# Transformer layer with grouped causal attention and a top-4 expert feed-forward

A Trainium2 kernel in raw Bass, and a series of changes to it. Each change is traced through the code, then its result is given.

The kernel loops over four batches, and inside each batch over four key/value groups with two query pairs `p` and two row halves `c` per group. The tensor engine projects, scores, multiplies by the values and sums. The scalar engine copies and exponentiates, GPSIMD adds the probabilities, and the vector engine does rope steps, row maxima, division, norms and routing. The sync engine moves inputs, weights, the second key copies (`kk[1]`, `kl[1]`) and the result. Small rings of buffers (`score`, `probs`, `block_max`, `roped`, `raw`) are handed over by counting semaphores, several of which start at the ring's size so that the first waits pass. After the groups of a batch come the output projection, norms, a gated layer, an eight-expert layer with top-4 routing and a last gated layer, with `Steps` making the vector engine wait on its own instructions.

## The inputs

The reference program's inputs, by name, type and shape:

~~~text
L0_attn_hidden_states: float32 [4, 1024, 128]
L0_attn_Wq: float32 [128, 1024]
L0_attn_Wk: float32 [128, 256]
L0_attn_Wv: float32 [128, 256]
L0_attn_Wo: float32 [1024, 128]
L0_ffn_lin0_w: float32 [128, 128]
L0_ffn_lin0_b: float32 [128]
L0_ffn_swi1_w1: float32 [128, 128]
L0_ffn_swi1_b1: float32 [128]
L0_ffn_swi1_w2: float32 [128, 128]
L0_ffn_swi1_b2: float32 [128]
L0_ffn_gate_w: float32 [8, 128]
L0_ffn_exp_w1: float32 [8, 128, 128]
L0_ffn_exp_w3: float32 [8, 128, 128]
L0_ffn_exp_w2: float32 [8, 128, 128]
L0_ffn_sh_w1: float32 [128, 256]
L0_ffn_sh_w3: float32 [128, 256]
L0_ffn_sh_w2: float32 [256, 128]
L0_ffn_lin1_w: float32 [128, 128]
L0_ffn_lin1_b: float32 [128]
L0_ffn_swi2_w1: float32 [128, 128]
L0_ffn_swi2_b1: float32 [128]
L0_ffn_swi2_w2: float32 [128, 128]
L0_ffn_swi2_b2: float32 [128]
~~~

## The kernel

This version passes the check below. Parts that the changes do not touch are left out, as marked.

~~~python
from contextlib import ExitStack
import numpy as np
import concourse.bass as bass
from concourse import mybir
F32 = mybir.dt.float32
F32R = mybir.dt.float32r
BF16 = mybir.dt.bfloat16
ALU = mybir.AluOpType
ACT = mybir.ActivationFunctionType
AX_X = mybir.AxisListType.X
B, S, HID = 4, 1024, 128
HKV, D = 4, 64
PAIRS = 2
NP = HKV * PAIRS
TILES = S // 128
HALF = 512
UNITS = 2 * NP
NE, TOPK = 8, 4
FFN_STEPS = NE + 2
EPS = 1e-5
MASKED = -1e30
ROPE_THETA = 10000.0
E_RING, P_RING, M_RING = 3, 6, 2
LAG = 2
PROJ_A, PROJ_B = 4, 2
ROPES_G = PROJ_A + PROJ_B
ROPES_B = ROPES_G * HKV
PROBS_U = (8, 16)
PROBS_P = sum(PROBS_U)
PROBS_G = PAIRS * PROBS_P
PROBS_B = HKV * PROBS_G
SCORES_G = ROPES_G + PROBS_G
SCORES_B = HKV * SCORES_G
assert SCORES_G % E_RING == 0 and PROBS_P % P_RING == 0 and PROBS_P % M_RING == 0
C_ID, C_ONES, C_TIE, C_COS, C_SIN, C_EPS, C_F32 = 0, 128, 192, 256, 256 + S, 256 + 2 * S, 257 + 2 * S
FFN_LOADS = 20
NORMS = 6
SWAP = [i ^ 1 for i in range(32)]
STEPS_B = 2 + 2 * 3 + 2 + 2 * 1 + 1 + 2 * 12 + 2 * 3
C_IDB, C_TRIQ, C_TRIK, C_SEL, C_BF = 0, 128, 256, 384, 384 + NE * 128
def rope_index(b, g, k):
    return b * ROPES_B + g * ROPES_G + k
def score_index(b, g, where, k, last=False):
    ahead = 0 if last else PROJ_A
    first = {0: 0, "A": PROBS_P, 1: PROBS_P + ahead, "B": 2 * PROBS_P + PROJ_A}[where]
    return b * SCORES_B + ROPES_G + g * SCORES_G + first + k
def project_index(b, g, k):
    if isinstance(g, int) and g == 0:
        return b * SCORES_B + k
    return score_index(b, g - 1, "A", k) if k < PROJ_A else score_index(b, g - 1, "B", k - PROJ_A)
def pieces(c):
    out = []
    for h in range(2):
        for i in range(4 * c, 4 * c + 4):
            for kh in range(c + 1):
                out.append((h, i, kh, HALF if kh < c else (i - 4 * c + 1) * 128))
    if c:
        out = [x for h in range(2) for kh in range(2) for x in out if x[0] == h and x[2] == kh]
    return out
EARLY = 4
def piece_plan(c):
    if c == 1:
        plan = [[] for _ in range(8)]
        for n in range(8):
            plan[3 + n // 3 if n < 6 else 5].append((1, 0, n))
        for n in range(EARLY):
            plan[6 + n // 2].append((1, 1, n))
        return plan
    plan = [[] for _ in range(4)]
    for n in range(EARLY, 16):
        plan[(n - EARLY) // 4].append((0, 1, n))
    return plan
def prob_index(b, g, p, c, n):
    return b * PROBS_B + g * PROBS_G + p * PROBS_P + c * PROBS_U[0] + n
def unit_index(b, g, p, c):
    return b * UNITS + g * 4 + p * 2 + c
ROPE_PLAN = {
# ... lines 78 to 83 left out
def build(nc, io, out):
    with ExitStack() as ctx:
        def sb(name, shape, dt=F32):
            return ctx.enter_context(nc.sbuf_tensor(name, shape, dt))
        def bank(name):
            return ctx.enter_context(nc.psum_tensor(name, [128, HALF], F32))
        def sem(name):
            return ctx.enter_context(nc.semaphore(name))
# ... lines 92 to 130 left out
        def ffn_buf(n):
            return attnT[:, n, :].rearrange("p (c t) -> p c t", c=2)
# ... lines 133 to 168 left out
        def groups(eng, body):
            with eng.Fori(0, HKV - 1) as g:
                body(g, False)
            body(HKV - 1, True)
        items = [(k, c) for k in [8, 9] + list(range(NE)) for c in range(2)]
        CB_FIRST = 4
        NI = len(items)
        block = ctx.enter_context(nc.Block())
        @block.sync
        def _(sp):
            x_v = io["x"].rearrange("b (n p) d -> b p n d", p=128)
            out_v = out.rearrange("b (n p) d -> b p n d", p=128)
            sp.dma_start(x_in[:], x_v[0]).then_inc(x_loaded, 16)
            sp.dma_start(cf[:], io["cf"]).then_inc(consts_in, 16)
            sp.dma_start(cb[:], io["cb"]).then_inc(consts_in, 16)
            wr = w_raw[:, 0:HKV * 384].rearrange("p (g n) -> p g n", g=HKV)
            wk = io["wk"].rearrange("p (g d) -> p g d", g=HKV)
            sp.dma_start(wr[:, :, 0:64], wk).then_inc(w_in, 16)
            sp.dma_start(wr[:, :, 64:128], wk).then_inc(w_in, 16)
            sp.dma_start(wr[:, :, 128:384], io["wq"].rearrange("p (g n) -> p g n", g=HKV)).then_inc(w_in, 16)
            sp.dma_start(w_raw[:, HKV * 384:HKV * 384 + 256], io["wv"]).then_inc(w_in, 16)
            loads = [(w_o[:], io["wo"].rearrange("(s p) n -> p s n", p=128)), (w_lin0[:], io["lin0_w"]),
                     (w_lin1[:], io["lin1_w"]), (gate_wT[:], io["gate_wT"])]
# ... lines 192 to 197 left out
            loads += [(biases[:, n:n + 1], io[name].rearrange("(d a) -> d a", a=1)) for n, name in enumerate(
                ("lin0_b", "swi1_b1", "swi1_b2", "lin1_b", "swi2_b1", "swi2_b2"))]
            assert len(loads) == FFN_LOADS
            for dst, src in loads:
                sp.dma_start(dst, src).then_inc(ffn_w_in, 16)
            sp.wait_ge(w_split, 1)
            def move(dst, src):
                return sp.dma_start(dst.bitcast(F32), src.bitcast(F32))
            def copy_keys(b, g):
                sp.wait_ge(rope_low, rope_index(b, g, 2) + 2)
                for dst, src in ((kk[1], kk[0]), (kl[1][0], kl[0][0]), (kl[1][1], kl[0][1])):
                    move(dst[:], src[:]).then_inc(k_copied, 16)
            def batch(b, last):
                sp.wait_ge(score_read, b * SCORES_B + E_RING)
                move(slab_a[:], w_qk[:, :, 0, 0:256]).then_inc(slab_a_in, 16)
                move(slab_b[:], w_qk[:, :, 0, 256:384]).then_inc(slab_b_in, 16)
                sp.wait_ge(v_kept, 4 * b + 4)
                for p in range(2):
                    sp.dma_start(v_g[p][:], v_all[:, :, 0:D]).then_inc(v_in[p], 16)
                copy_keys(b, 0)
                with sp.Fori(0, HKV - 1) as g:
                    nx = g + 1
                    sp.wait_ge(score_full, project_index(b, g, ROPES_G - 1) + 1)
                    for slab, n0, n1, there in ((slab_a, 0, 256, slab_a_in), (slab_b, 256, 384, slab_b_in)):
                        move(slab[:], w_qk[:, :, bass.ds(nx, 1), n0:n1].rearrange("p a o n -> p a (o n)")
                                     ).then_inc(there, 16)
                    for p in range(2):
                        sp.wait_ge(pv_done, prob_index(b, g, p, 0, PROBS_P) + P_RING)
                        sp.dma_start(v_g[p][:], v_all[:, :, bass.ds(nx * D, D)]).then_inc(v_in[p], 16)
                    copy_keys(b, nx)
                sp.wait_ge(mid_done, 2 * b + 2)
                if not last:
                    sp.dma_start(x_in[:], one(x_v, b + 1)).then_inc(x_loaded, 16)
                sp.wait_ge(out_ready, 2 * b + 2)
                sp.dma_start(one(out_v, b), x_mid[:]).then_inc(out_stored, 16)
            def one(v, b):
                return v[bass.ds(b, 1), :, :, :].rearrange("o p n d -> (o p) n d")
            with sp.Fori(0, B - 1) as b:
                batch(b, False)
            batch(B - 1, True)
            sp.wait_ge(out_stored, 16 * B)
        @block.tensor
        def _(pe):
            mm = nc.tensor.matmul
            pe.sem_inc(pv_done, P_RING)
            pe.sem_inc(sum_done, 2)
            def split_product(dst, w, x, done=None):
                mm(dst, w[0], x[0], start=True, stop=False)
                mm(dst, w[1], x[0], start=False, stop=False)
                ins = mm(dst, w[0], x[1], start=False, stop=True)
                if done is not None:
                    ins.then_inc(done, 1)
            def project(b, g, k):
                n, c = k // 2, k % 2
                i = project_index(b, g, k)
                if k in (0, PROJ_A):
                    pe.wait_ge(slab_a_in if k == 0 else slab_b_in, 16 * (b * HKV + g + 1))
                pe.wait_ge(score_read, i + 1)
                w = [slab_a[:, a, n * 128:n * 128 + 128] if k < PROJ_A else slab_b[:, a, :] for a in range(2)]
                x = [xT[:, a, c * HALF:c * HALF + HALF] for a in range(2)]
                split_product(score[k % E_RING][:, :], w, x, score_full)
            def block_scores(b, g, p, c, n):
                h, i, kh, width = pieces(c)[n]
                q = prob_index(b, g, p, c, n)
                if c == 0 and n == 0:
                    pe.wait_ge(rope_low, rope_index(b, g, PROJ_A if p == 0 else ROPES_G) + 2)
                    if p == 1:
                        pe.wait_ge(k_copied, 48 * (b * HKV + g + 1))
                pe.wait_ge(max_read, q + 1)
                dst, whole = block_max[n % M_RING], 256 if width <= 256 else HALF
                diagonal = kh == c
                ins = mm(dst[:, 0:whole], qa[p][h][:, i * 128:i * 128 + 128], kk[p][:, kh * HALF:kh * HALF + whole],
                         start=True, stop=not diagonal)
                if diagonal:
                    ins = mm(dst[:, width - 128:width], identb, tri_q, start=False, stop=True)
                ins.then_inc(max_full, 1)
            def max_rows(b, g, p, c):
                v = unit_index(b, g, p, c)
                pe.wait_ge(max_ready, v + 1)
                pe.wait_ge(recip_done, v + 1)
                for h in range(2):
                    r = 64 * (1 - h)
                    for i in range(4):
                        ins = mm(m_bank[r:r + 2, i * 128:i * 128 + 128], neg_max[:, c, h, i, :], identb,
                                 start=True, stop=True)
                ins.then_inc(max_row, 1)
            def sums(b, g, p, c, last):
                v = unit_index(b, g, p, c)
                pe.wait_ge(p_added, prob_index(b, g, p, c, PROBS_U[c]) + P_RING)
                if not (last and p and c):
                    pe.wait_ge(max_kept, v + 2)
                pe.wait_ge(recip_done, v + 2)
                for h in range(2):
                    ins = mm(m_bank[64 * h:64 * h + 64, :], ones, psums[:, c, h, :], start=True, stop=True)
                ins.then_inc(sum_done, 1)
            def unit(b, g, p, c, last, first_item):
                steps = 4 * (c + 1)
                plan = piece_plan(c)
                v = unit_index(b, g, p, c)
                for j in range(steps + LAG):
                    if j < steps:
                        off = max(0, j - 4 * c) * 128
                        even = off // 256 * 256
                        for h in range(2):
                            k = c * PROBS_U[0] + 2 * j + h
                            if j == 0 and h == 0:
                                pe.wait_ge(max_kept, v + 1)
                            pe.wait_ge(score_read, score_index(b, g, p, k, last) + 1)
                            dst = score[(first_item + k) % E_RING]
                            cols = slice(c * HALF + even, c * HALF + HALF)
                            mm(dst[:, even:], kk[p][:, j * 128:j * 128 + 128], qa[p][h][:, cols], start=True, stop=False)
                            ins = mm(dst[:, even:], kl[p][h][:, j * 128:j * 128 + 128], qb[p][h][:, cols],
                                     start=False, stop=j < 4 * c)
                            if j >= 4 * c:
                                ins = mm(dst[:, off:off + 128], identb, tri_k, start=False, stop=True)
                            ins.then_inc(score_full, 1)
                        for ahead, cc, n in plan[j]:
                            if not ahead:
                                block_scores(b, g, p, cc, n)
                            elif p == 0:
                                block_scores(b, g, 1, cc, n)
                            elif not last:
                                block_scores(b, g + 1, 0, cc, n)
                    if j == 2 and (p, c) != (0, 0):
                        sums(b, g, *((p, 0) if c else (0, 1)), last)
                    if j == steps - 1:
                        if c == 0:
                            max_rows(b, g, p, 1)
                        elif p == 0:
                            max_rows(b, g, 1, 0)
                        elif not last:
                            max_rows(b, g + 1, 0, 0)
                    if j >= LAG:
                        t = j - LAG
                        off = max(0, t - 4 * c) * 128
                        if t == 0:
                            pe.wait_ge(o_kept, v + 1)
                            if c == 0:
                                pe.wait_ge(v_in[p], 16 * (b * HKV + g + 1))
                        for h in range(2):
                            k = c * PROBS_U[0] + 2 * t + h
                            pe.wait_ge(score_read, score_index(b, g, p, k, last) + 1 + E_RING)
                            mm(o_bank[c][64 * h:64 * h + 64, off:], v_g[p][:, t, :], probs[:, k % P_RING, off:],
                               start=(t == 0), stop=(t == steps - 1)).then_inc(pv_done, 1)
            def group(b, g, last):
                for p in range(2):
                    first_item = ROPES_G + p * (PROBS_P + (0 if last else PROJ_A))
                    for c in range(2):
                        unit(b, g, p, c, last, first_item)
                    if not last:
                        for k in (range(PROJ_A) if p == 0 else range(PROJ_A, ROPES_G)):
                            project(b, g + 1, k)
                sums(b, g, 1, 1, last)
            pe.wait_ge(consts_in, 32)
            pe.wait_ge(zeroed, 2)
            with pe.Fori(0, B) as b:
                for t in range(TILES):
                    pe.wait_ge(ln_done, TILES * b + t + 1)
                    ins = nc.tensor.transpose(block_max[t // 4][:, t % 4 * 128:t % 4 * 128 + 128], x_norm[:, t, :], ident)
# ... lines 357 to 374 left out
                groups(pe, lambda g, last: group(b, g, last))
                pe.wait_ge(ffn_w_in, 16 * FFN_LOADS)
                pe.wait_ge(o_kept, UNITS * b + UNITS + 2)
                for t in range(TILES):
                    for s in range(NP):
# ... lines 380 to 404 left out
                for i in range(NI + 2):
                    if i == CB_FIRST - 1:
                        for c in range(2):
                            pe.wait_ge(gate_parts, 2 * b + c + 1)
                            for t in range(4):
                                ins = nc.tensor.transpose(gate_bank[c][:, :].bitcast(BF16)[:, t * 128:t * 128 + 128],
# ... lines 411 to 449 left out
        def _(act):
            A = nc.scalar.activation
            act.sem_inc(score_read, E_RING)
            def keep_raw(b, g, k):
                i, r = project_index(b, g, k), rope_index(b, g, k)
                before = 2 if k < 2 else 6 if k < PROJ_A else 4
                act.wait_ge(score_full, i + 1)
                act.wait_ge(swapped, r - before + 1 + ROPES_G)
                A(raw[:, k % 4, :], score[k % E_RING][:, :], ACT.Copy).then_inc(score_read, 1)
            def keep_high(b, g, k):
                r, c = rope_index(b, g, k), k % 2
                cols = slice(c * HALF, c * HALF + HALF)
                act.wait_ge(rope_sum, r + 1)
                if k < 2:
                    act.wait_ge(k_copied, 48 * (b * HKV + g))
                    A(kk[0][:, cols], roped[:, c, :], ACT.Copy).then_inc(rope_high, 1)
                    return
                p = 0 if k < PROJ_A else 1
                for dst in (qa, qb):
                    for h in range(2):
                        ins = A(dst[p][h][64 * h:64 * h + 64, cols], roped[64 * h:64 * h + 64, c, :], ACT.Copy)
                ins.then_inc(rope_high, 1)
            def keep_max(b, g, p, c):
                v = unit_index(b, g, p, c)
                cols = slice(c * HALF, c * HALF + HALF)
                act.wait_ge(max_row, v + 1)
                A(qb[p][0][64:66, cols], m_bank[64:66, :], ACT.Copy)
                A(qb[p][1][0:2, cols], m_bank[0:2, :], ACT.Copy).then_inc(max_kept, 1)
            def deviations(b, n, first, count):
                act.wait_ge(var_ready, NORMS * b + n + 1)
                A(dev[:, first:first + count], mean_var[:, first:first + count, 1], ACT.Sqrt,
                  bias=cf[:, C_EPS:C_EPS + 1]).then_inc(dev_ready, 1)
            def unit(b, g, p, c, last, first_item):
                steps = 4 * (c + 1)
                for j in range(steps):
                    for stage, k in ROPE_PLAN.get((p, c, j), []):
                        if stage == "low" and not (p == 1 and last):
                            keep_high(b, g + p, k)
                    off = max(0, j - 4 * c) * 128
                    for h in range(2):
                        k = c * PROBS_U[0] + 2 * j + h
                        m = prob_index(b, g, p, 0, k)
                        act.wait_ge(score_full, score_index(b, g, p, k, last) + 1)
                        act.wait_ge(pv_done, m + 1)
                        act.wait_ge(p_added, m + 1)
                        A(probs[:, k % P_RING, off:], score[(first_item + k) % E_RING][:, off:], ACT.Exp,
                          scale=float(D) ** -0.5).then_inc(score_read, 1)
                if c == 0:
                    keep_max(b, g, p, 1)
                elif p == 0:
                    keep_max(b, g, 1, 0)
                elif not last:
                    keep_max(b, g + 1, 0, 0)
            def group(b, g, last):
                for p in range(2):
                    first_item = ROPES_G + p * (PROBS_P + (0 if last else PROJ_A))
                    for c in range(2):
                        unit(b, g, p, c, last, first_item)
                    if not last:
                        for k in (range(PROJ_A) if p == 0 else range(PROJ_A, ROPES_G)):
                            keep_raw(b, g + 1, k)
            act.wait_ge(w_in, 64)
            wr = w_raw[:, 0:HKV * 384].rearrange("p (g n) -> p g n", g=HKV)
            A(w_qk[:, 0, :, :], wr, ACT.Copy)
            A(w_v[:, 0, :], w_raw[:, HKV * 384:HKV * 384 + 256], ACT.Copy).then_inc(w_high, 1)
            act.wait_ge(consts_in, 32)
            with act.Fori(0, B) as b:
                deviations(b, 0, 0, TILES)
                for a in range(2):
                    act.wait_ge(x_turned, 2 * b + a + 1)
                    A(xT[:, 0, a * HALF:a * HALF + HALF], block_max[a][:, :], ACT.Copy).then_inc(x_high, 1)
                for k in range(ROPES_G):
                    if k == PROJ_A:
                        for kh in range(2):
                            keep_high(b, 0, kh)
                    keep_raw(b, 0, k)
                for u in range(4):
                    act.wait_ge(v_proj, 4 * b + u + 1)
                    A(v_all[:, 2 * u:2 * u + 2, :], o_bank[u % 2][:, :].rearrange("p (t n) -> p t n", t=2),
                      ACT.Copy).then_inc(v_kept, 1)
                for k in range(2, PROJ_A):
                    keep_high(b, 0, k)
                keep_max(b, 0, 0, 0)
                groups(act, lambda g, last: group(b, g, last))
                act.wait_ge(ffn_w_in, 16 * FFN_LOADS)
                for a in range(2):
                    deviations(b, 1 + a, 4 * a, 4)
                deviations(b, 3, 0, TILES)
                for c in range(2):
                    act.wait_ge(x2_turned, 2 * b + c + 1)
                    A(x2T[:, c, :], block_max[c][:, :], ACT.Copy).then_inc(x2_kept, 1)
                for c in range(2):
                    act.wait_ge(lin0_done, 2 * b + c + 1)
                    A(hT[:, c, :], score[c][:, :], ACT.Identity, bias=biases[:, 0:1]).then_inc(h_kept, 1)
                for c in range(2):
                    act.wait_ge(swi1_done, 2 * b + c + 1)
                    A(aT[:, c, :], score[c][:, :], ACT.Silu, bias=biases[:, 1:2]).then_inc(a_kept, 1)
                for c in range(2):
                    act.wait_ge(gate_z, 2 * b + c + 1)
                    A(gex[:, c, :, :], gz[:, c, :, :], ACT.Exp).then_inc(gate_exp, 1)
                for i in range(NI):
                    c = items[i][1]
                    if i == CB_FIRST:
                        for cc in range(2):
                            act.wait_ge(gate_turned, 2 * b + cc + 1)
                            A(combT[:, cc, :], gate_bank[cc][:, :].bitcast(BF16)[:, 0:HALF], ACT.Copy).then_inc(comb_kept, 1)
                    act.wait_ge(ex_full, NI * b + i + 1)
                    if i >= 2:
                        act.wait_ge(ex_gu, NI * b + i - 1)
                    A(gT[:, c, :], score[c][:, :], ACT.Silu).then_inc(ex_g, 1)
                for c in range(2):
                    act.wait_ge(ex_y, NI * b + NI - 1 + c)
                    A(yT[:, c, :], o_bank[c][:, :], ACT.Copy).then_inc(y_kept, 1)
                for c in range(2):
                    act.wait_ge(lin1_done, 2 * b + c + 1)
                    A(hT[:, c, :], score[c][:, :], ACT.Identity, bias=biases[:, 3:4]).then_inc(h3_kept, 1)
                for c in range(2):
                    act.wait_ge(swi2_done, 2 * b + c + 1)
                    A(aT[:, c, :], score[c][:, :], ACT.Silu, bias=biases[:, 4:5]).then_inc(a2_kept, 1)
                for c in range(2):
                    deviations(b, 4 + c, 4 * c, 4)
        @block.gpsimd
        def _(pool):
            pool.sem_inc(p_added, P_RING)
            for p in range(2):
                for h in range(2):
                    r = 64 * (1 - h)
                    pool.memset(kl[p][h][:].bitcast(F32), 0.0)
                    ins = pool.memset(qb[p][h][:].bitcast(F32), 0.0)
            ins.then_inc(zeroed, 1)
            pool.wait_ge(zeroed, 1)
            for p in range(2):
                for h in range(2):
                    r = 64 * (1 - h)
                    ins = pool.memset(kl[p][h][r:r + 2, :].bitcast(F32), 1.0)
            ins.then_inc(zeroed, 1)
            pool.wait_ge(consts_in, 32)
            def turn(b, g, k):
                r, c = rope_index(b, g, k), k % 2
                pool.wait_ge(swapped, r + 1 + ROPES_G)
                pool.tensor_tensor(turned[:, c, :], turned[:, c, :], cf[:, C_SIN + c * HALF:C_SIN + c * HALF + HALF],
                                   ALU.mult).then_inc(sin_done, 1)
            def unit(b, g, p, c, last):
                for j in range(4 * (c + 1)):
                    for stage, k in ROPE_PLAN.get((p, c, j), []):
                        if stage == "turn" and not (p == 1 and last):
                            turn(b, g + p, k)
                    if j == 0:
                        continue
                    off = max(0, j - 4 * c) * 128
                    for h in range(2):
                        k = c * PROBS_U[0] + 2 * j + h
                        m = prob_index(b, g, p, 0, k)
                        dst = psums[:, c, h, off:]
                        pool.wait_ge(score_read, score_index(b, g, p, k, last) + 1 + E_RING)
                        if j == 1:
                            if h == 0:
                                pool.wait_ge(sum_done, unit_index(b, g, p, c) + 1)
                            ins = pool.tensor_tensor(dst, probs[:, (k - 2) % P_RING, off:], probs[:, k % P_RING, off:],
                                                     ALU.add)
                            if off:
                                ins = pool.tensor_copy(psums[:, c, h, 0:off], probs[:, (k - 2) % P_RING, 0:off])
                            ins.then_inc(p_added, 3 if h else 1)
                        else:
                            pool.wait_ge(p_added, m - 1 + P_RING)
                            pool.tensor_tensor(dst, dst, probs[:, k % P_RING, off:], ALU.add).then_inc(p_added, 1)
            def group(b, g, last):
                for p in range(2):
                    for c in range(2):
                        unit(b, g, p, c, last)
            with pool.Fori(0, B) as b:
                for k in range(PROJ_A):
                    turn(b, 0, k)
                groups(pool, lambda g, last: group(b, g, last))
        @block.vector
        def _(dve):
            V = nc.vector
            dve.sem_inc(max_read, M_RING)
            dve.sem_inc(recip_done, 2)
            dve.sem_inc(o_kept, 2)
            dve.sem_inc(swapped, ROPES_G)
            dve.sem_inc(rope_low, 2)
            class Steps:
                def __init__(self, b):
                    self.b, self.base, self.n, self.deviations = b, b * STEPS_B, 0, 0
                def __call__(self, ins):
                    self.n += 1
                    ins.then_inc(ln_step, 1)
                    dve.wait_ge(ln_step, self.base + self.n)
            def statistics(step, src, tiles):
                n = len(tiles)
                for t in tiles:
                    ins = V.bn_stats(stats[:, t, :], src(t))
                step(ins)
                V.memset(unused[:], 0.0)
                for t in tiles:
                    ins = V.bn_aggr(mean_var[:, t, :], stats[:, t, :])
                step.deviations += 1
                ins.then_inc(var_ready, 1)
                dve.wait_ge(dev_ready, NORMS * step.b + step.deviations)
                step(V.reciprocal(rstd[:, tiles[0]:tiles[0] + n], dev[:, tiles[0]:tiles[0] + n]))
            def normalise(dst, src, t):
                return V.tensor_scalar(dst, src, mean_var[:, t, 0:1], rstd[:, t:t + 1], ALU.subtract, ALU.mult)
            def rope_work(b, g, stage, k):
                r, c = rope_index(b, g, k), k % 2
                cols = slice(c * HALF, c * HALF + HALF)
                if stage == "turn":
                    dve.wait_ge(rope_low, r + 1)
                    dve.wait_ge(score_read, project_index(b, g, k) + 1 + E_RING)
                    V.tensor_tensor(roped[:, c, :], raw[:, k % 4, :], cf[:, C_COS + c * HALF:C_COS + c * HALF + HALF],
                                    ALU.mult)
                    V.stream_shuffle(turned[:, c, :], raw[:, k % 4, :], SWAP).then_inc(swapped, 1)
                elif stage == "sum":
                    dve.wait_ge(sin_done, r + 1)
                    dve.wait_ge(swapped, r + 1 + ROPES_G)
                    V.tensor_tensor(roped[:, c, :], roped[:, c, :], turned[:, c, :], ALU.add).then_inc(rope_sum, 1)
                else:
                    dve.wait_ge(rope_high, r + 1)
                    for h in range(2):
# ... lines 669 to 671 left out
                        else:
                            p = 0 if k < PROJ_A else 1
                            ins = V.tensor_tensor(qa[p][h][64 * (1 - h):64 * (1 - h) + 64, cols], roped[half, c, :],
                                                  qb[p][h][half, cols], ALU.subtract)
                    ins.then_inc(rope_low, 1)
            def block_maximum(b, g, p, c, n):
                h, i, kh, width = pieces(c)[n]
                q = prob_index(b, g, p, c, n)
                dve.wait_ge(max_full, q + 1)
                V.reduce_max(maxes[:, c, h, kh, i % 4:i % 4 + 1], block_max[n % M_RING][:, 0:width], AX_X
                             ).then_inc(max_read, 1)
                if n == PROBS_U[c] - 1:
                    negate(b, g, p, c)
# ... lines 685 to 693 left out
                V.tensor_scalar(neg_max[:, c, :, :, 0], top_v, -1.0, None, ALU.mult).then_inc(max_step, 1)
                dve.wait_ge(max_step, m0 + 1)
                V.scalar_tensor_tensor(out=neg_max[:, c, :, :, 1], in0=top_v, scalar=-1.0, in1=neg_max[:, c, :, :, 0],
                                       op0=ALU.mult, op1=ALU.subtract).then_inc(max_ready, 1)
            def divide(b, g, p, c):
                v = unit_index(b, g, p, c)
                dve.wait_ge(o_kept, v + 2)
                dve.wait_ge(sum_done, v + 1 + 2)
                V.reciprocal(recip[:], m_bank[:, :]).then_inc(recip_done, 1)
                dve.wait_ge(recip_done, v + 1 + 2)
                dve.wait_ge(pv_done, prob_index(b, g, p, c, PROBS_U[c]) + P_RING)
                if isinstance(g, int):
                    dst = attnT[:, 2 * g + p, c * HALF:c * HALF + HALF]
                else:
                    dst = attnT[:, bass.ds(2 * g + p, 1), c * HALF:c * HALF + HALF].rearrange("p o t -> p (o t)")
                V.tensor_tensor(dst, o_bank[c][:, :], recip[:], ALU.mult).then_inc(o_kept, 1)
            def unit(b, g, p, c, last):
                plan = piece_plan(c)
                for j in range(4 * (c + 1)):
                    for stage, k in ROPE_PLAN.get((p, c, j), []):
                        if not (p == 1 and last):
                            rope_work(b, g + p, stage, k)
                    for ahead, cc, n in plan[j]:
                        if not ahead:
                            block_maximum(b, g, p, cc, n)
                        elif p == 0:
                            block_maximum(b, g, 1, cc, n)
                        elif not last:
                            block_maximum(b, g + 1, 0, cc, n)
                    if j == 3 and (p, c) != (0, 0):
                        divide(b, g, *((p, 0) if c else (0, 1)))
            def group(b, g, last):
                for p in range(2):
                    for c in range(2):
                        unit(b, g, p, c, last)
                divide(b, g, 1, 1)
            def route(step, b, c):
                ex = gex[:, c, :, :]
                mine = ex.unsqueeze(3).to_broadcast([128, 4, NE, NE])
                other = ex.unsqueeze(2).to_broadcast([128, 4, NE, NE])
                tie = cf[:, C_TIE:C_TIE + 64].rearrange("p (a e j) -> p a e j", a=1, e=NE).to_broadcast([128, 4, NE, NE])
                dve.wait_ge(gate_parts, 2 * b + c)
                dve.wait_ge(gate_exp, 2 * b + c + 1)
                V.tensor_tensor(gcmp, other, mine, ALU.is_gt)
                step(V.tensor_tensor(geq, other, mine, ALU.is_equal))
                step(V.tensor_tensor(geq, geq, tie, ALU.mult))
                step(V.tensor_tensor(gcmp, gcmp, geq, ALU.add))
                step(V.tensor_reduce(grank[:], gcmp, AX_X, ALU.add))
                step(V.scalar_tensor_tensor(out=grank[:], in0=grank[:], scalar=TOPK - 0.5, in1=ex,
                                            op0=ALU.is_lt, op1=ALU.mult))
# ... lines 744 to 746 left out
                for part in range(3):
                    cols = slice(part * NE, part * NE + NE)
                    ins = V.tensor_copy(gpart[:, c, :, cols], grank[:])
                    if part < 2:
                        step(ins)
                        step(V.tensor_tensor(grank[:], grank[:], gpart[:, c, :, cols], ALU.subtract))
                ins.then_inc(gate_parts, 1)
            dve.wait_ge(w_high, 1)
            wr = w_raw[:, 0:HKV * 384].rearrange("p (g n) -> p g n", g=HKV)
            V.tensor_tensor(w_qk[:, 1, :, :], wr, w_qk[:, 0, :, :], ALU.subtract)
            V.tensor_tensor(w_v[:, 1, :], w_raw[:, HKV * 384:HKV * 384 + 256], w_v[:, 0, :], ALU.subtract).then_inc(w_split, 1)
            dve.wait_ge(zeroed, 2)
            dve.wait_ge(consts_in, 32)
            with dve.Fori(0, B) as b:
# ... lines 761 to 772 left out
                            rope_work(b, 0, stage, k)
                for n in range(PROBS_U[0]):
                    block_maximum(b, 0, 0, 0, n)
                for n in range(EARLY):
                    block_maximum(b, 0, 0, 1, n)
                groups(dve, lambda g, last: group(b, g, last))
                dve.wait_ge(out_stored, 16 * b)
                for a in range(2):
                    tiles = list(range(4 * a, 4 * a + 4))
                    dve.wait_ge(wo_done, 2 * b + a + 1)
                    src = lambda t: o_bank[t // 4][:, t % 4 * 128:t % 4 * 128 + 128]
                    statistics(step, src, tiles)
                    for t in tiles:
                        ins = normalise(x_mid[:, t, :], src(t), t)
                    step(ins)
                    V.tensor_tensor(x_mid[:, 4 * a:4 * a + 4, :], x_mid[:, 4 * a:4 * a + 4, :], x_in[:, 4 * a:4 * a + 4, :],
                                    ALU.add).then_inc(mid_step, 1)
                dve.wait_ge(mid_step, 2 * b + 2)
                statistics(step, lambda t: x_mid[:, t, :], list(range(TILES)))
                for t in range(TILES):
                    ins = normalise(x_norm[:, t, :], x_mid[:, t, :], t)
                ins.then_inc(mid_done, 2)
                for c in range(2):
                    dve.wait_ge(a_kept, 2 * b + c + 1)
                    V.scalar_tensor_tensor(out=h1T[:, c, :], in0=block_max[c][:, :], scalar=biases[:, 2:3], in1=aT[:, c, :],
                                           op0=ALU.add, op1=ALU.mult).then_inc(h1_kept, 1)
                for c in range(2):
                    dve.wait_ge(gate_z, 2 * b + c)
                    dve.wait_ge(gate_done, 2 * b + c + 1)
                    lg = gate_bank[c][:, 0:4 * NE].rearrange("p (t e) -> p t e", e=NE)
                    step(V.tensor_reduce(gsum[:], lg, AX_X, ALU.max))
                    V.tensor_tensor(gz[:, c, :, :], lg, gsum[:].unsqueeze(2).to_broadcast([128, 4, NE]),
                                    ALU.subtract).then_inc(gate_z, 1)
                step(V.memset(psums[:, 0, 0, :], 0.0))
                for i in range(NI):
                    k, c = items[i]
# ... lines 809 to 818 left out
                for c in range(2):
                    dve.wait_ge(a2_kept, 2 * b + c + 1)
                    V.scalar_tensor_tensor(out=h1T[:, c, :], in0=block_max[c][:, :], scalar=biases[:, 5:6], in1=aT[:, c, :],
                                           op0=ALU.add, op1=ALU.mult).then_inc(hf_kept, 1)
                for c in range(2):
                    tiles = list(range(4 * c, 4 * c + 4))
# ... lines 825 to 830 left out
                    V.tensor_tensor(x_mid[:, 4 * c:4 * c + 4, :], x_mid[:, 4 * c:4 * c + 4, :],
                                    x_norm[:, 4 * c:4 * c + 4, :], ALU.add).then_inc(out_ready, 1)
                assert step.n == STEPS_B, step.n
def constants():
# ... lines 835 to 856 left out
_INS = {"x": "L0_attn_hidden_states", "wq": "L0_attn_Wq", "wk": "L0_attn_Wk", "wv": "L0_attn_Wv", "wo": "L0_attn_Wo"}
# ... lines 858 to 860 left out
def kernel(**inputs):
# ... lines 862 to 869 left out
    io = {n: nc.dram_tensor(f"in_{n}", a.shape, _mybir.dt.from_np(a.dtype), kind="ExternalInput").ap()
          for n, a in arrays.items()}
    out = nc.dram_tensor("out_0", (B, S, HID), F32, kind="ExternalOutput").ap()
# ... lines 873 to 876 left out
~~~

## The check

Each version is built for the chip and then run in the instruction-level simulator with its race detector on. The run must end, and the outputs must be finite and agree with the reference within bounds. A version can fail by a data race (a PSUM bank conflict among them), a semaphore race, a deadlock, NaN or inf, wrong values, a read of memory that it has not written, or a refusal by the build. The simulator fills memory that was never written with NaN and refuses most reads of bytes that still belong to an earlier tile.

## Change 1, to the kernel above

~~~diff
--- before.py
+++ after.py
@@ -177,6 +177,8 @@
         @block.sync
         def _(sp):
             x_v = io["x"].rearrange("b (n p) d -> b p n d", p=128)
+            sp.sem_inc(out_stored, 16)
+            sp.sem_inc(k_copied, 48)
             out_v = out.rearrange("b (n p) d -> b p n d", p=128)
             sp.dma_start(x_in[:], x_v[0]).then_inc(x_loaded, 16)
             sp.dma_start(cf[:], io["cf"]).then_inc(consts_in, 16)
@@ -461,7 +463,7 @@
                 cols = slice(c * HALF, c * HALF + HALF)
                 act.wait_ge(rope_sum, r + 1)
                 if k < 2:
-                    act.wait_ge(k_copied, 48 * (b * HKV + g))
+                    act.wait_ge(k_copied, 48 * (b * HKV + g + 1))
                     A(kk[0][:, cols], roped[:, c, :], ACT.Copy).then_inc(rope_high, 1)
                     return
                 p = 0 if k < PROJ_A else 1
@@ -797,7 +799,8 @@
                     V.scalar_tensor_tensor(out=h1T[:, c, :], in0=block_max[c][:, :], scalar=biases[:, 2:3], in1=aT[:, c, :],
                                            op0=ALU.add, op1=ALU.mult).then_inc(h1_kept, 1)
                 for c in range(2):
-                    dve.wait_ge(gate_z, 2 * b + c)
+                    if c:
+                        dve.wait_ge(gate_z, 2 * b + 1)
                     dve.wait_ge(gate_done, 2 * b + c + 1)
                     lg = gate_bank[c][:, 0:4 * NE].rearrange("p (t e) -> p t e", e=NE)
                     step(V.tensor_reduce(gsum[:], lg, AX_X, ALU.max))
~~~

The change starts `out_stored` at 16 and `k_copied` at 48, raises the `k_copied` threshold in `keep_high` alone, and skips the `gate_z` wait for `c == 0`. Two things are to be checked: whether the unchanged `k_copied` wait in `block_scores` covers the copies into `kk[1]` and `kl[1]`, and whether the unchanged `out_stored` waits cover each finished store from `x_mid`.

`copy_keys` issues three transfers that add 16 each, so 48 per group, and `k_copied` now starts at 48. In the first group of the first batch, `block_scores` with `p == 1`, `c == 0`, `n == 0` waits for `48 * (b * HKV + g + 1)`, which is 48. The start value alone meets that. Its `rope_low` wait, at 8, counts vector steps; the transfers start at a `rope_low` of 4 and report their end only in `k_copied`. Nothing then orders the first matmul's read of `kk[1][:, 0:256]` after the copy from `kk[0]` into `kk[1]`, which is a data race.

`out_stored` starts at 16 and gains 16 per batch. The vector engine's `16 * b` is 16 in the second batch and passes without the first store. The closing `16 * B` is 64 and passes with three of four stores. This second fault lies behind the first batch's attention groups, so the read of `kk[1]` is met first.

Verdict: it fails with a data race.

Result: the version failed with a data race.

~~~text
RaceCondition: Single-core race (core 0)
READ(kk1) without proper synchronization with prior op WRITE(kk1) that updates k_copied to 64, but this READ only waited on k_copied >= 48. The prior op is SDMA packets on HWDGE queue of SP (qSPDynamicHW) engines 0,1,2,3,4,5,6,7,8,9,10,11,12,13,14,15 (#31 on engine 0).
Prior Instruction I-106 :  SP DMACopy wait:S[rope_low]>=R[SP_tmp_103] out=[dt.float32@kk1_set:[[1024, 128], [1, 1024]]] in=[dt.float32@kk0_set:[[1024, 128], [1, 1024]]] queue=qSPDynamicHW mode=Copy oob_is_err=True cce_op=AluOpType.bypass single_packet=False ant_dge_precooked=False  update:S[k_copied]+=16
[cut]
~~~

## Change 2, to the kernel above

~~~diff
--- before.py
+++ after.py
@@ -204,7 +204,7 @@
             def move(dst, src):
                 return sp.dma_start(dst.bitcast(F32), src.bitcast(F32))
             def copy_keys(b, g):
-                sp.wait_ge(rope_low, rope_index(b, g, 2) + 2)
+                sp.wait_ge(rope_low, rope_index(b, g, 2))
                 for dst, src in ((kk[1], kk[0]), (kl[1][0], kl[0][0]), (kl[1][1], kl[0][1])):
                     move(dst[:], src[:]).then_inc(k_copied, 16)
             def batch(b, last):
@@ -260,7 +260,7 @@
                 h, i, kh, width = pieces(c)[n]
                 q = prob_index(b, g, p, c, n)
                 if c == 0 and n == 0:
-                    pe.wait_ge(rope_low, rope_index(b, g, PROJ_A if p == 0 else ROPES_G) + 2)
+                    pe.wait_ge(rope_low, rope_index(b, g, PROJ_A if p == 0 else ROPES_G))
                     if p == 1:
                         pe.wait_ge(k_copied, 48 * (b * HKV + g + 1))
                 pe.wait_ge(max_read, q + 1)
@@ -281,12 +281,9 @@
                         ins = mm(m_bank[r:r + 2, i * 128:i * 128 + 128], neg_max[:, c, h, i, :], identb,
                                  start=True, stop=True)
                 ins.then_inc(max_row, 1)
-            def sums(b, g, p, c, last):
+            def sums(b, g, p, c):
                 v = unit_index(b, g, p, c)
                 pe.wait_ge(p_added, prob_index(b, g, p, c, PROBS_U[c]) + P_RING)
-                if not (last and p and c):
-                    pe.wait_ge(max_kept, v + 2)
-                pe.wait_ge(recip_done, v + 2)
                 for h in range(2):
                     ins = mm(m_bank[64 * h:64 * h + 64, :], ones, psums[:, c, h, :], start=True, stop=True)
                 ins.then_inc(sum_done, 1)
@@ -319,7 +316,7 @@
                             elif not last:
                                 block_scores(b, g + 1, 0, cc, n)
                     if j == 2 and (p, c) != (0, 0):
-                        sums(b, g, *((p, 0) if c else (0, 1)), last)
+                        sums(b, g, *((p, 0) if c else (0, 1)))
                     if j == steps - 1:
                         if c == 0:
                             max_rows(b, g, p, 1)
@@ -347,7 +344,7 @@
                     if not last:
                         for k in (range(PROJ_A) if p == 0 else range(PROJ_A, ROPES_G)):
                             project(b, g + 1, k)
-                sums(b, g, 1, 1, last)
+                sums(b, g, 1, 1)
             pe.wait_ge(consts_in, 32)
             pe.wait_ge(zeroed, 2)
             with pe.Fori(0, B) as b:
@@ -628,7 +625,6 @@
             dve.sem_inc(recip_done, 2)
             dve.sem_inc(o_kept, 2)
             dve.sem_inc(swapped, ROPES_G)
-            dve.sem_inc(rope_low, 2)
             class Steps:
                 def __init__(self, b):
                     self.b, self.base, self.n, self.deviations = b, b * STEPS_B, 0, 0
@@ -654,7 +650,6 @@
                 r, c = rope_index(b, g, k), k % 2
                 cols = slice(c * HALF, c * HALF + HALF)
                 if stage == "turn":
-                    dve.wait_ge(rope_low, r + 1)
                     dve.wait_ge(score_read, project_index(b, g, k) + 1 + E_RING)
                     V.tensor_tensor(roped[:, c, :], raw[:, k % 4, :], cf[:, C_COS + c * HALF:C_COS + c * HALF + HALF],
                                     ALU.mult)
@@ -697,7 +692,6 @@
                                        op0=ALU.mult, op1=ALU.subtract).then_inc(max_ready, 1)
             def divide(b, g, p, c):
                 v = unit_index(b, g, p, c)
-                dve.wait_ge(o_kept, v + 2)
                 dve.wait_ge(sum_done, v + 1 + 2)
                 V.reciprocal(recip[:], m_bank[:, :]).then_inc(recip_done, 1)
                 dve.wait_ge(recip_done, v + 1 + 2)
@@ -732,7 +726,6 @@
                 mine = ex.unsqueeze(3).to_broadcast([128, 4, NE, NE])
                 other = ex.unsqueeze(2).to_broadcast([128, 4, NE, NE])
                 tie = cf[:, C_TIE:C_TIE + 64].rearrange("p (a e j) -> p a e j", a=1, e=NE).to_broadcast([128, 4, NE, NE])
-                dve.wait_ge(gate_parts, 2 * b + c)
                 dve.wait_ge(gate_exp, 2 * b + c + 1)
                 V.tensor_tensor(gcmp, other, mine, ALU.is_gt)
                 step(V.tensor_tensor(geq, other, mine, ALU.is_equal))
@@ -797,7 +790,6 @@
                     V.scalar_tensor_tensor(out=h1T[:, c, :], in0=block_max[c][:, :], scalar=biases[:, 2:3], in1=aT[:, c, :],
                                            op0=ALU.add, op1=ALU.mult).then_inc(h1_kept, 1)
                 for c in range(2):
-                    dve.wait_ge(gate_z, 2 * b + c)
                     dve.wait_ge(gate_done, 2 * b + c + 1)
                     lg = gate_bank[c][:, 0:4 * NE].rearrange("p (t e) -> p t e", e=NE)
                     step(V.tensor_reduce(gsum[:], lg, AX_X, ALU.max))
~~~

The change removes the initial count of `rope_low` with the matching offsets, and drops waits in `sums`, `divide`, `route`, `rope_work` and the gate loop. Two things are to be checked: whether the matmuls in `sums` overwrite `m_bank` only after `keep_max` and `divide` have read it, and whether every remaining `rope_low` wait covers the same rope steps as before.

The closing `sums(b, g, 1, 1)` of a group that is not the last writes all of `m_bank` after `max_rows(b, g + 1, 0, 0)` has put rows there for `keep_max`. Its remaining wait, `p_added`, covers additions and the exponentials they need, and `keep_max` stands behind those exponentials. The overwrite is unordered, a fault at a group's end.

`rope_low` now counts from 0. `copy_keys` asks for two steps of its group and `block_scores` for four or six, the same steps that `+ 2` gave over a start of 2.

`roped[:, c, :]` has two slots, `c = k % 2`. The "low" step of `k == 0` reads slot 0 and the "turn" of `k == 2` writes it. The deleted `dve.wait_ge(rope_low, r + 1)`, 3 over a start of 2, asked for that low step. What remains is `score_read` at 2 + 1 + 3 = 6, met by the scalar engine's third `keep_raw`, which it issues ahead of the `keep_high` that the low step needs. The write to `roped` races the read. This lead-in of batch 0 precedes every group, so it is met before `m_bank`.

Verdict: it fails with a data race.

Result: the version failed with a data race.

~~~text
RaceCondition: Single-core race (core 0)
WRITE(roped) without proper synchronization with prior op READ(roped) which is DVE instruction #37, but this WRITE is only synchronized with DVE instructions through #36.
Prior Instruction I-4163 : DVE TensorTensor wait:S[rope_high]>=R[DVE_tmp_4148] out=[dt.float32r@kl00_set:[[1024, 64], [1, 512]]] in=[dt.float32@roped_set:[[1024, 64], [1, 512]], dt.float32r@kk0_set:[[1024, 64], [1, 512]]] op=AluOpType.subtract 
Current Instruction I-4171 : DVE TensorTensor wait:S[score_read]>=R[DVE_tmp_4168] out=[dt.float32@roped_set:[[1024, 128], [1, 512]]] in=[dt.float32@raw_set+1024:[[2048, 128], [1, 512]], dt.float32@cf_set+256:[[2305, 128], [1, 512]]] op=AluOpType.mult 
~~~

## Change 3, to the kernel above

~~~diff
--- before.py
+++ after.py
@@ -586,7 +586,7 @@
             pool.wait_ge(consts_in, 32)
             def turn(b, g, k):
                 r, c = rope_index(b, g, k), k % 2
-                pool.wait_ge(swapped, r + 1 + ROPES_G)
+                pool.wait_ge(swapped, r + 1)
                 pool.tensor_tensor(turned[:, c, :], turned[:, c, :], cf[:, C_SIN + c * HALF:C_SIN + c * HALF + HALF],
                                    ALU.mult).then_inc(sin_done, 1)
             def unit(b, g, p, c, last):
@@ -605,11 +605,10 @@
                         if j == 1:
                             if h == 0:
                                 pool.wait_ge(sum_done, unit_index(b, g, p, c) + 1)
-                            ins = pool.tensor_tensor(dst, probs[:, (k - 2) % P_RING, off:], probs[:, k % P_RING, off:],
-                                                     ALU.add)
                             if off:
-                                ins = pool.tensor_copy(psums[:, c, h, 0:off], probs[:, (k - 2) % P_RING, 0:off])
-                            ins.then_inc(p_added, 3 if h else 1)
+                                pool.tensor_copy(psums[:, c, h, 0:off], probs[:, (k - 2) % P_RING, 0:off])
+                            pool.tensor_tensor(dst, probs[:, (k - 2) % P_RING, off:], probs[:, k % P_RING, off:],
+                                               ALU.add).then_inc(p_added, 3 if h else 1)
                         else:
                             pool.wait_ge(p_added, m - 1 + P_RING)
                             pool.tensor_tensor(dst, dst, probs[:, k % P_RING, off:], ALU.add).then_inc(p_added, 1)
~~~

The change lowers the `swapped` threshold in `turn` by `ROPES_G`, and puts the `tensor_copy` into `psums` ahead of the addition that now always increments `p_added`. Two things are to be checked: whether `turn` reads `turned` only after the `stream_shuffle` of the same `k` has written it, and whether `p_added` covers the columns `0:off` of `psums`.

`dve.sem_inc(swapped, ROPES_G)` sets `swapped` to 6 at the head of the vector program. `turn` for `r == 0` now waits for 1, so it passes before the `stream_shuffle` has written `turned`. The old threshold of 7 also carried a second order: the vector engine issues that shuffle only after `dve.wait_ge(zeroed, 2)`, which the last of GPSIMD's ones-memsets raises.

Without it, the memset of `kl[1][0][64:66, :]` can be in flight when `turn` issues over 128 partitions. The Trainium skill's page "GPSIMD Engine Reference" states that consecutive Pool instructions are no barrier between Q7 cores. Nothing then makes the Pool engine wait for that memset before `turn` writes the same partitions of `turned`, a serialization hazard between two Pool instructions. It is met as `turn` issues; the early read of `turned` is the second fault of the same instruction.

The `tensor_copy` runs only for `c == 0`, where `off` is 128 at `j == 1`. Each core takes its instructions in FIFO order and the addition completes when all cores have, so `p_added` covers columns `0:off`.

Verdict: it fails with a data race.

Result: the version failed with a data race.

~~~text
RaceCondition: Serialization hazard (Pool instruction with Q7 core 0 writing SBUF partitions 64-79 then Pool instruction with Q7 core 4 writing SBUF partitions 64-79): the earlier instruction is Pool instruction #15 and engine Pool is only synchronized with Pool instructions through #12 when the current instruction issues; two Q7 cores both reading, or both writing, the same 16 SBUF partitions at the same time can corrupt data and hang the Pool engine (seen on trn2 hardware). Make the Pool engine wait for the earlier instruction's completion before it issues the current one.
Earlier instruction:
I-3436 :  PL Memset out=[dt.float32@kl10_set+65536:[[1024, 2], [1, 1024]]] mode=Const constant=1065353216 
Current instruction:
[cut]
~~~

## Change 4, to the kernel above

~~~diff
--- before.py
+++ after.py
@@ -732,7 +732,8 @@
                 mine = ex.unsqueeze(3).to_broadcast([128, 4, NE, NE])
                 other = ex.unsqueeze(2).to_broadcast([128, 4, NE, NE])
                 tie = cf[:, C_TIE:C_TIE + 64].rearrange("p (a e j) -> p a e j", a=1, e=NE).to_broadcast([128, 4, NE, NE])
-                dve.wait_ge(gate_parts, 2 * b + c)
+                if c:
+                    dve.wait_ge(gate_parts, 2 * b + 1)
                 dve.wait_ge(gate_exp, 2 * b + c + 1)
                 V.tensor_tensor(gcmp, other, mine, ALU.is_gt)
                 step(V.tensor_tensor(geq, other, mine, ALU.is_equal))
~~~

The change skips the `gate_parts` wait in `route` when `c` is 0 and keeps the wait for `2 * b + 1` when `c` is 1. Two things are to be checked: whether the first `route` of a batch writes `grank` only after the previous batch's last `tensor_copy` has read it, and whether `gpart` is rewritten only after the tensor engine's transposes have read it.

The last `tensor_copy` of a `route` reads `grank` and increments `gate_parts`. In the next `route` the first write to `grank` is `step(V.tensor_reduce(grank[:], gcmp, AX_X, ALU.add))`. Three `step` calls stand ahead of it: the `is_equal` into `geq`, the multiplication into `geq` and the addition into `gcmp`. Each increments `ln_step` on its own instruction and makes the vector engine wait for that count. The Trainium skill's page "PSUM — Partial Sum Buffer" calls VectorE's queue strict FIFO, so these completions lie behind the copy, and `grank` is free.

The transposes of a batch precede the next batch's `block_scores` in the tensor engine's program. A transpose is a matmul, and matmuls complete in program order. `block_scores` raises `max_full`, and the next batch's `block_maximum` waits for it. That batch's `route` waits for `gate_exp`, which needs `gz` from the gate loop, and the gate loop stands behind those `block_maximum` calls. `gpart` is therefore rewritten only after the transposes have read it.

Verdict: it passes the check.

Result: the version passed the check.

## Change 5, to the kernel above

~~~diff
--- before.py
+++ after.py
@@ -513,6 +513,7 @@
             A(w_qk[:, 0, :, :], wr, ACT.Copy)
             A(w_v[:, 0, :], w_raw[:, HKV * 384:HKV * 384 + 256], ACT.Copy).then_inc(w_high, 1)
             act.wait_ge(consts_in, 32)
+            act.wait_ge(ffn_w_in, 16 * FFN_LOADS)
             with act.Fori(0, B) as b:
                 deviations(b, 0, 0, TILES)
                 for a in range(2):
@@ -531,7 +532,6 @@
                     keep_high(b, 0, k)
                 keep_max(b, 0, 0, 0)
                 groups(act, lambda g, last: group(b, g, last))
-                act.wait_ge(ffn_w_in, 16 * FFN_LOADS)
                 for a in range(2):
                     deviations(b, 1 + a, 4 * a, 4)
                 deviations(b, 3, 0, TILES)
~~~

The change moves the scalar engine's wait for all `FFN_LOADS` transfers from after the attention groups to before its batch loop. Two things are to be checked: whether every transfer counted by `ffn_w_in` can finish without scalar work that follows the new wait, and whether one wait before the loop covers the reads of `biases` in every batch.

The sync engine issues its early transfers in this order: `x_in`, `cf`, `cb`, four `w_in` loads, then `for dst, src in loads`, each adding 16 to `ffn_w_in`. The assertion fixes 20 loads, so the count reaches 320. The engine's next wait, `sp.wait_ge(w_split, 1)`, comes after the last of them, and their sources are inputs in DRAM. The scalar engine's part in `w_split`, the copy that raises `w_high`, stands ahead of the new wait, as does `act.sem_inc(score_read, E_RING)`. So the count of 320 needs nothing that the new wait holds back, and no circle forms.

The threshold `16 * FFN_LOADS` is 320, the full count of all 20 transfers, and it carries no batch index. `biases` is filled by six of those loads, once, ahead of the loop. Every scalar read, at columns 0, 1, 3 and 4, follows the wait in the scalar program in all four batches. The vector engine reads columns 2 and 5 after `a_kept` and `a2_kept`, which scalar instructions behind that wait raise.

Verdict: it passes the check.

Result: the version passed the check.

## Change 6, to the kernel above

~~~diff
--- before.py
+++ after.py
@@ -797,7 +797,8 @@
                     V.scalar_tensor_tensor(out=h1T[:, c, :], in0=block_max[c][:, :], scalar=biases[:, 2:3], in1=aT[:, c, :],
                                            op0=ALU.add, op1=ALU.mult).then_inc(h1_kept, 1)
                 for c in range(2):
-                    dve.wait_ge(gate_z, 2 * b + c)
+                    if c:
+                        dve.wait_ge(gate_z, 2 * b + 1)
                     dve.wait_ge(gate_done, 2 * b + c + 1)
                     lg = gate_bank[c][:, 0:4 * NE].rearrange("p (t e) -> p t e", e=NE)
                     step(V.tensor_reduce(gsum[:], lg, AX_X, ALU.max))
~~~

The change skips the vector engine's `gate_z` wait for `c == 0` in the gate loop and keeps the wait for `2 * b + 1` when `c` is 1. Two things are to be checked: whether the first reduction of a batch writes `gsum` only after the previous batch's last subtraction has read it, and whether `gz` is rewritten only after the scalar engine's `Exp` has read it.

The subtraction for `c == 1` is the last reader of `gsum` in the gate loop. The next vector line is `step(V.memset(psums[:, 0, 0, :], 0.0))`. `Steps.__call__` increments `ln_step` on that memset and makes the vector engine wait for it. VectorE's queue is strict FIFO, so the memset's completion lies behind the subtraction. The next batch's first `step(V.tensor_reduce(gsum[:], lg, AX_X, ALU.max))` is issued after that wait, and in batch 0 the skipped threshold was 0. Inside a batch, `if c: dve.wait_ge(gate_z, 2 * b + 1)` still holds the second reduction behind the first subtraction.

`gz[:, c, :, :]` is read by the scalar engine's `Exp` and written again one batch later. In the scalar program the `Exp` precedes the `Silu` pair that raises `a2_kept`, and that queue is strict FIFO too. The vector engine waits for `a2_kept` at `2 * b + c + 1`, up to `2 * b + 2`, before it leaves the batch. Both reads of `gz` are finished when the next batch writes it.

Verdict: it passes the check.

Result: the version passed the check.

## Change 7, to the kernel above

~~~diff
--- before.py
+++ after.py
@@ -732,7 +732,6 @@
                 mine = ex.unsqueeze(3).to_broadcast([128, 4, NE, NE])
                 other = ex.unsqueeze(2).to_broadcast([128, 4, NE, NE])
                 tie = cf[:, C_TIE:C_TIE + 64].rearrange("p (a e j) -> p a e j", a=1, e=NE).to_broadcast([128, 4, NE, NE])
-                dve.wait_ge(gate_parts, 2 * b + c)
                 dve.wait_ge(gate_exp, 2 * b + c + 1)
                 V.tensor_tensor(gcmp, other, mine, ALU.is_gt)
                 step(V.tensor_tensor(geq, other, mine, ALU.is_equal))
~~~

The change removes the `gate_parts` wait at the head of `route` for both values of `c`. Two things are to be checked: whether the reduction into `grank` is ordered after the preceding `route`'s last `tensor_copy` has read it, and whether the first writes to `gcmp` and `geq` are ordered after their last readers.

`grank` is last read in a `route` by the `tensor_copy` of `part == 2`. The following `route` first writes it in `step(V.tensor_reduce(grank[:], gcmp, AX_X, ALU.add))`. Ahead of that stand three `step` calls, on `geq`, `geq` and `gcmp`, each of which raises `ln_step` and waits for it on the vector engine. VectorE takes its queue in strict FIFO order, so a completed instruction that was issued behind the copy shows that the copy has finished. This holds from `c == 0` to `c == 1` and from one batch to the next, with no use of `gate_parts`.

`geq` is read by the addition into `gcmp`, and `gcmp` by the reduction into `grank`; both are `step` calls, so the engine waits for them on the spot. Behind them the `part` loop makes four more `step` calls, two for `part == 0` and two for `part == 1`, and these cover every vector instruction of that `route` in front of them. The next `route` writes `gcmp` and `geq` after all of these waits.

Verdict: it passes the check.

Result: the version passed the check.

## Change 8, on top of change 4

~~~diff
--- before.py
+++ after.py
@@ -177,6 +177,8 @@
         @block.sync
         def _(sp):
             x_v = io["x"].rearrange("b (n p) d -> b p n d", p=128)
+            sp.sem_inc(out_stored, 16)
+            sp.sem_inc(k_copied, 48)
             out_v = out.rearrange("b (n p) d -> b p n d", p=128)
             sp.dma_start(x_in[:], x_v[0]).then_inc(x_loaded, 16)
             sp.dma_start(cf[:], io["cf"]).then_inc(consts_in, 16)
@@ -235,7 +237,7 @@
             with sp.Fori(0, B - 1) as b:
                 batch(b, False)
             batch(B - 1, True)
-            sp.wait_ge(out_stored, 16 * B)
+            sp.wait_ge(out_stored, 16 * B + 16)
         @block.tensor
         def _(pe):
             mm = nc.tensor.matmul
@@ -262,7 +264,7 @@
                 if c == 0 and n == 0:
                     pe.wait_ge(rope_low, rope_index(b, g, PROJ_A if p == 0 else ROPES_G) + 2)
                     if p == 1:
-                        pe.wait_ge(k_copied, 48 * (b * HKV + g + 1))
+                        pe.wait_ge(k_copied, 48 * (b * HKV + g + 2))
                 pe.wait_ge(max_read, q + 1)
                 dst, whole = block_max[n % M_RING], 256 if width <= 256 else HALF
                 diagonal = kh == c
@@ -461,7 +463,7 @@
                 cols = slice(c * HALF, c * HALF + HALF)
                 act.wait_ge(rope_sum, r + 1)
                 if k < 2:
-                    act.wait_ge(k_copied, 48 * (b * HKV + g))
+                    act.wait_ge(k_copied, 48 * (b * HKV + g + 1))
                     A(kk[0][:, cols], roped[:, c, :], ACT.Copy).then_inc(rope_high, 1)
                     return
                 p = 0 if k < PROJ_A else 1
@@ -777,7 +779,7 @@
                 for n in range(EARLY):
                     block_maximum(b, 0, 0, 1, n)
                 groups(dve, lambda g, last: group(b, g, last))
-                dve.wait_ge(out_stored, 16 * b)
+                dve.wait_ge(out_stored, 16 * b + 16)
                 for a in range(2):
                     tiles = list(range(4 * a, 4 * a + 4))
                     dve.wait_ge(wo_done, 2 * b + a + 1)
@@ -798,7 +800,8 @@
                     V.scalar_tensor_tensor(out=h1T[:, c, :], in0=block_max[c][:, :], scalar=biases[:, 2:3], in1=aT[:, c, :],
                                            op0=ALU.add, op1=ALU.mult).then_inc(h1_kept, 1)
                 for c in range(2):
-                    dve.wait_ge(gate_z, 2 * b + c)
+                    if c:
+                        dve.wait_ge(gate_z, 2 * b + 1)
                     dve.wait_ge(gate_done, 2 * b + c + 1)
                     lg = gate_bank[c][:, 0:4 * NE].rearrange("p (t e) -> p t e", e=NE)
                     step(V.tensor_reduce(gsum[:], lg, AX_X, ALU.max))
~~~

The change starts `out_stored` at 16 and `k_copied` at 48, raises the thresholds of their waits equally, and skips the `gate_z` wait for `c == 0`. Two things are to be checked: whether each wait on `k_copied` and `out_stored`, counted from a nonzero start, covers the same transfers as before, and whether a batch's first write of `gsum` follows the previous batch's last read.

`copy_keys` adds 3 × 16 = 48 per group over a start of 48. With n = `b * HKV + g`, `block_scores` waits for 48(n + 2): the start and the copies of groups 0 to n. `keep_high` waits for 48(n + 1): the start and groups 0 to n − 1, whose copies read `kk[0]`. Copies of group n + 1 cannot fill a count early. `copy_keys` needs that group's `rope_low`, which needs `rope_high` from `keep_high`, which has waited for all copies up to group n. `out_stored` starts at 16 and takes 16 per batch: `16 * b + 16` means b stores, and `16 * B + 16`, 80, means all four.

The subtraction for `c == 1` reads `gsum`, and the vector engine then runs `step(V.memset(psums[:, 0, 0, :], 0.0))`, which waits on `ln_step` for that memset. VectorE's queue is strict FIFO, so the wait covers the subtraction. The next batch's first reduction into `gsum` is issued after it. For `c == 1` the wait at `2 * b + 1` keeps the two halves apart.

Verdict: it passes the check.

Result: the version passed the check.

## Change 9, on top of change 7

~~~diff
--- before.py
+++ after.py
@@ -796,7 +796,6 @@
                     V.scalar_tensor_tensor(out=h1T[:, c, :], in0=block_max[c][:, :], scalar=biases[:, 2:3], in1=aT[:, c, :],
                                            op0=ALU.add, op1=ALU.mult).then_inc(h1_kept, 1)
                 for c in range(2):
-                    dve.wait_ge(gate_z, 2 * b + c)
                     dve.wait_ge(gate_done, 2 * b + c + 1)
                     lg = gate_bank[c][:, 0:4 * NE].rearrange("p (t e) -> p t e", e=NE)
                     step(V.tensor_reduce(gsum[:], lg, AX_X, ALU.max))
~~~

The change removes the vector engine's `gate_z` wait from the gate loop for both values of `c`. Two things are to be checked: whether the reduction into `gsum` for `c == 1` is ordered after the subtraction for `c == 0` has read it, and whether a batch's first reduction into `gsum` is ordered after the previous batch's last subtraction.

In the gate loop, `step(V.tensor_reduce(gsum[:], lg, AX_X, ALU.max))` writes `gsum` and waits for its own completion. The subtraction that follows reads `gsum` and increments only `gate_z`; no `step` encloses it. With the `gate_z` wait gone, the vector engine goes on to `c == 1`, waits for `gate_done` at `2 * b + 2`, which reports the second half's logits and does not count the subtraction, and issues the next reduction into the one `gsum`. The last count of its own that the engine has waited for is the first reduction's. The Trainium skill's page "VectorE: DVE Perf Modes" calls the flush between two vector instructions a start-to-start gap, not a fence. The write of `gsum` for `c == 1` is unordered with the read for `c == 0`, and this is a data race in the first batch.

Between batches the order holds: `step(V.memset(psums[:, 0, 0, :], 0.0))` follows the loop, its wait covers the second subtraction behind which it is queued, and the next batch's first reduction comes later.

Verdict: it fails with a data race.

Result: the version failed with a data race.

~~~text
RaceCondition: Single-core race (core 0)
WRITE(gsum) without proper synchronization with prior op READ(gsum) which is DVE instruction #474, but this WRITE is only synchronized with DVE instructions through #473.
Prior Instruction I-5075 : DVE TensorTensor wait:S[ln_step]>=R[DVE_tmp_5072] out=[dt.float32@gz_set:[[64, 128], [1, 32]]] in=[dt.float32@score2_set:[[512, 128], [1, 32]], dt.float32@gsum_set:[[4, 128], [1, 4], [0, 8]]] op=AluOpType.subtract  update:S[gate_z]++1
Current Instruction I-5077 : DVE TensorReduce wait:S[gate_done]>=R[DVE_tmp_4150] out=[dt.float32@gsum_set:[[4, 128], [1, 4]]] in=[dt.float32@m_bank_set:[[512, 128], [8, 4], [1, 8]]] op=AluOpType.max axis=AxisListType.X  update:S[ln_step]++1
~~~
